# A change to a kernel

A Trainium2 kernel in raw Bass. Each change is traced through the code before it is run; then its result is given, and at the end why.

## The inputs

From the reference program:

~~~python
kernel_name = 'mk_macaron_d1_jaxref_r2_87d737'
~~~

The reference program's inputs, by name, type and shape:

~~~text
L0_attn_x: float32 [2, 4096, 512]
L0_attn_Wq: float32 [512, 512]
L0_attn_Wk: float32 [512, 512]
L0_attn_Wv: float32 [512, 512]
L0_attn_Wo: float32 [512, 512]
L0_attn_bo: float32 [512]
L0_ffn_attn_mask: bool [2048, 2048]
L0_ffn_Wg: float32 [512, 16]
L0_ffn_Wq: float32 [16, 512, 64]
L0_ffn_bq: float32 [16, 64]
L0_ffn_Wkv: float32 [16, 512, 128]
L0_ffn_bkv: float32 [16, 128]
L0_ffn_Wo: float32 [16, 64, 512]
L0_ffn_bo: float32 [512]
L0_ffn_ln_g: float32 [512]
L0_ffn_ln_b: float32 [512]
~~~

## The kernel

This version passes the check below. Parts that the changes do not touch are left out, as marked.

~~~python
from contextlib import ExitStack
import concourse.bass as bass
from concourse import mybir
P = 128
BATCH, LEN, E = 2, 4096, 512
H, D = 16, 32
QUADS = P // D
GROUPS = E // P
C = 128
CHUNKS = LEN // C
DA = D + 1
TOK = BATCH * C
EPS = 1e-5
X_UP = 64.0
TOP = 2.0 ** 14
SUM_DOWN = 2.0 ** -27
V_SCALE = 2.0 ** -11
ATTN_UP = 2.0 ** 15
# ... lines 19 to 25 left out
HI, LO = 0, 1
PASSES = ((HI, HI), (HI, LO), (LO, HI))
SLOTS = 4
STACK = 3 * D
# ... lines 30 to 33 left out
class Signal:
    def __init__(self, sem, per, by=1, base=0):
        self.sem, self.per, self.by, self.base = sem, per, by, base
    def upto(self, i, k=0):
        return self.sem, self.at(i, k)
    def at(self, i, k=0):
        return i * (self.per * self.by) + (self.base + self.by * (k + 1))
def build(nc, x, Wq, Wk, Wv, Wo, attn_bo, ln_g, ln_b, out):
    with ExitStack() as ctx:
        def sb(name, shape, dt=F32):
            return ctx.enter_context(nc.sbuf_tensor(name, shape, dt))
# ... lines 45 to 48 left out
        def sig(name, per, by=1, base=0):
            return Signal(sem(name), per, by, base)
# ... lines 51 to 53 left out
        gain = sb("gain", [P, E])
        shift = sb("shift", [P, E])
        obias = sb("obias", [P, E])
        neg_half = sb("neg_half", [P, BATCH])
        ones_row = sb("ones_row", [1, P])
        norm_max = sb("norm_max", [1, 4])
        wT = [sb(f"wT{m}", [P, 2, GROUPS, E], F16) for m in range(4)]
# ... lines 61 to 70 left out
        out_scale = sb("out_scale", [P, 1])
        X = sb("X", [P, 2, BATCH, E])
        X1 = sb("X1", [P, BATCH, E])
        X1BO = sb("X1BO", [P, 2, BATCH, E])
# ... lines 75 to 79 left out
        stat2 = sb("stat2", [P, BATCH, 2])
        var0 = sb("var0", [P, BATCH])
        var1 = sb("var1", [P, BATCH])
        var2 = sb("var2", [P, BATCH])
        rstd0 = sb("rstd0", [P, BATCH])
        rstd1 = sb("rstd1", [P, BATCH])
        rstd2 = sb("rstd2", [P, BATCH])
# ... lines 87 to 89 left out
        XT = sb("XT", [P, 2, GROUPS, TOK], F16)
        PHI = sb("PHI", [P, 4, E])
        QN = sb("QN", [P, BATCH, H, SLOTS, D], F16)
        QS = [sb(f"QS{p}", [P, H, TOK], F16) for p in range(2)]
        KS = [sb(f"KS{p}", [P, H, TOK], F16) for p in range(2)]
        KN = [sb(f"KN{p}", [P, BATCH, H, SLOTS, D], F16) for p in range(2)]
        VN = [sb(f"VN{p}", [P, BATCH, 2, H, DA], F16) for p in range(2)]
        AM = sb("AM", [P, 4, E])
        A = sb("A", [P, BATCH, 2, GROUPS, E], F16)
        wnat = [A[:, m].rearrange("p f g q -> p (f g q)").bitcast(F32).rearrange("p (c e) -> p c e", c=GROUPS)
                for m in range(2)]
        wnat += [QS[m][:].rearrange("p h t -> p (h t)").bitcast(F32).rearrange("p (c e) -> p c e", c=GROUPS)
                 for m in range(2)]
        S = sb("S", [P, BATCH, 2, WIDTH])
        SC_HI = sb("SC_HI", [P, BATCH, 2, WIDTH], F16)
        SS = sb("SS", [P, BATCH, 2, WIDTH], F16)
        DEN = sb("DEN", [P, BATCH, 2, H // 2])
        RDEN = sb("RDEN", [P, BATCH, 2, H // 2])
        ATTN = sb("ATTN", [P, BATCH, 2, E], F16)
        AT = sb("AT", [P, BATCH, 2, E], F16)
# ... lines 110 to 115 stand in the diff
        PJ = [PJ2[:, i] for i in range(2)]
        SC = [ps(f"SC{i}") for i in range(2)]
        AV2 = ps("AV", (P, 2, E))
        w_loaded = [sem(f"w_loaded{m}") for m in range(4)]
# ... lines 120 to 141 left out
        stat2_raw, stat2_done = sig("stat2_raw", 2), sig("stat2_done", 2)
        var0_done, var1_done, var2_done = sig("var0_done", 1), sig("var1_done", 1), sig("var2_done", 1)
        neg_mean_done, offset1_done = sig("neg_mean_done", 1), sig("offset1_done", 1)
        rstd0_done, rstd1_done, rstd2_done = sig("rstd0_done", 1), sig("rstd1_done", 1), sig("rstd2_done", 1)
        x1bo_done = sig("x1bo_done", 1)
        g0_done, g2_done = sig("g0_done", 2), sig("g2_done", 2)
        x_gained, x1_done, xn_done = sig("x_gained", 2), sig("x1_done", 2), sig("xn_done", 2)
        x_hi, x_lo = sig("x_hi", 2), sig("x_lo", 2)
        q_filled, q_exp, q_relu = sig("q_filled", 2), sig("q_exp", 2), sig("q_relu", 2)
        q_phi, q_hi, q_lo, q_spread = sig("q_phi", 2), sig("q_hi", 2), sig("q_lo", 2), sig("q_spread", 2)
        k_filled, k_exp, k_relu = sig("k_filled", 2), sig("k_exp", 2), sig("k_relu", 2)
        k_phi, k_hi, k_lo, k_spread = sig("k_phi", 2), sig("k_hi", 2), sig("k_lo", 2), sig("k_spread", 2)
        v_filled, v_hi, v_lo = sig("v_filled", 2), sig("v_hi", 2), sig("v_lo", 2)
        x_turned = [sig(f"x_turned{b}", 1, 16) for b in range(BATCH)]
        q_turned = [sig(f"q_turned{b}", 1, 16) for b in range(BATCH)]
        k_turned = [sig(f"k_turned{b}", 1, 16) for b in range(BATCH)]
        attn_turned = [sig(f"attn_turned{b}", 1, 16) for b in range(BATCH)]
        sc_filled, sc_masked = sig("sc_filled", 8), sig("sc_masked", 4)
        sc_copied, sc_cut = sig("sc_copied", 4), sig("sc_cut", 4)
        a_hi, a_lo = sig("a_hi", 8), sig("a_lo", 8)
        a_lo_last = sig("a_lo_last", 4)
        av_filled, den_done, rden_done, attn_done = (sig("av_filled", 4), sig("den_done", 2),
                                                     sig("rden_done", 2), sig("attn_done", 2))
        st_filled = sig("st_filled", 4)
        s_added, s_hi, s_lo = sig("s_added", 2), sig("s_hi", 2), sig("s_lo", 2)
        attn_hi, attn_lo = sig("attn_hi", 2), sig("attn_lo", 2)
# ... lines 168 to 173 stand in the diff
        NORMS = AV2[:, 0]
        spare = [SC[0], SC[1], AV2[:, 1]]
        W_BANKS = PJ + [spare[k % 3] for k in range(4 * GROUPS - 2)]
        W_REUSE = len(PJ + spare)
        class Step:
# ... lines 179 to 181 left out
            def chunk(self, ahead):
                return self.t * 2 + (self.r + ahead)
            def parity(self, ahead):
                return (self.r + ahead) % 2
            def pair(self, ahead, by):
                return self.t * by + ((self.r + ahead) // 2 + 1) * by
            def has(self, ahead):
                return not self.number or 0 <= self.chunk(ahead) < steps
            def before(self):
                if self.number and self.chunk(0) == -1:
                    return Step(0, steps + 2)
# ... lines 193 to 201 left out
        def pair_wait(eng, sems, st, ahead, by):
            eng.wait_ge(sems[st.parity(ahead)], st.pair(ahead, by))
        passed = {e: sem(f"passed_{e}") for e in ("sp", "pool", "dve", "act")}
# ... lines 205 to 208 left out
        def _(sp):
            def load_x(i):
                sp.dma_start(X[:, i], x[:, i * C:(i + 1) * C, :].rearrange("b p e -> p b e")).then_inc(x_loaded[i], 16)
            load_x(0)
            sp.dma_start(gain[:], ln_g.rearrange("(a n) -> a n", a=1).to_broadcast([P, E])).then_inc(gain_loaded, 16)
            sp.dma_start(shift[:], ln_b.rearrange("(a n) -> a n", a=1).to_broadcast([P, E])).then_inc(shift_loaded, 16)
            def load_w(j):
                m = W_ORDER[j]
                sp.dma_start(wnat[m], weights[m].rearrange("(c p) e -> p c e", p=P)).then_inc(w_loaded[m], 16)
            def load_bias():
                sp.dma_start(obias[:], attn_bo.rearrange("(a n) -> a n", a=1).to_broadcast([P, E])).then_inc(obias_loaded, 16)
# ... lines 220 to 223 left out
            def ops(st):
                s, n, f, back = st.chunk(0), st.chunk(1), st.chunk(2), st.chunk(-1)
                PROJECT, ATTEND, FRONT, FINISH = st.has(1), st.has(0), st.has(2), st.has(-1)
                class Ops:
                    def turn_x(b):
                        if not FRONT:
                            return
                        if PROJECT:
                            sp.wait_ge(*v_filled.upto(n, b))
                            stand(sp, "sp")
                        sp.wait_ge(*x_lo.upto(f, b))
# ... lines 235 to 237 left out
                    def turn_k(b):
                        if not PROJECT:
                            return
                        if FINISH:
                            sp.wait_ge(*sc_filled.upto(back, 4 * b + 3))
                            stand(sp, "sp")
                        sp.wait_ge(*k_lo.upto(n, b))
                        stand(sp, "sp")
                        sp.wait_ge(*k_spread.upto(n, b))
                        stand(sp, "sp")
                        sp.dma_start_transpose(KS[st.parity(1)][:, :, b * C:(b + 1) * C],
                                               KN[st.parity(1)][:, b].rearrange("p h s d -> p (h s d)")).then_inc(k_turned[b].sem, 16)
                    def turn_q(b):
                        if not PROJECT:
                            return
                        if FINISH:
                            sp.wait_ge(*av_filled.upto(back, 2 * b + 1))
                            stand(sp, "sp")
                        else:
                            sp.wait_ge(wT_hi, (4 if ATTEND else 3) * GROUPS)
                        sp.wait_ge(*q_lo.upto(n, b))
                        stand(sp, "sp")
                        sp.wait_ge(*q_spread.upto(n, b))
                        stand(sp, "sp")
                        sp.dma_start_transpose(QS[st.parity(1)][:, :, b * C:(b + 1) * C],
                                               QN[:, b].rearrange("p h s d -> p (h s d)")).then_inc(q_turned[b].sem, 16)
                    def turn_attn(b):
                        if not ATTEND:
                            return
                        if FINISH:
                            sp.wait_ge(*out_filled.upto(back, b))
                            stand(sp, "sp")
                        sp.wait_ge(*attn_lo.upto(s, b))
# ... lines 271 to 276 stand in the diff
                prev.turn_q(0)
                prev.turn_attn(0)
                prev.turn_q(1)
                prev.turn_attn(1)
# ... lines 281 to 298 left out
            run(sp, body)
            def closing():
                fourth, third, second = ops(Step(0, steps - 3)), ops(Step(0, steps - 2)), ops(Step(0, steps - 1))
                fourth.turn_q(0)
                fourth.turn_attn(0)
                fourth.turn_attn(1)
                fourth.turn_x(0)
                fourth.turn_x(1)
                fourth.turn_q(1)
# ... lines 308 to 319 stand in the diff
        def _(pool):
            g = nc.gpsimd
            count = [0]
            def link(ins):
                count[0] += 1
                ins.then_inc(pool_step, 1)
                pool.wait_ge(pool_step, count[0])
            g.memset(neg_half[:], -0.5)
# ... lines 328 to 338 left out
            def ops(st):
                s, n, f, back = st.chunk(0), st.chunk(1), st.chunk(2), st.chunk(-1)
                PROJECT, ATTEND, FRONT, FINISH = st.has(1), st.has(0), st.has(2), st.has(-1)
                class Ops:
                    def x1_bias():
# ... lines 344 to 348 left out
                        if FINISH:
                            pool.wait_ge(*x2_done.upto(back, 1))
                        g.tensor_tensor(X1BO[:, st.parity(1)], X1[:],
                                        obias[:].unsqueeze(1).to_broadcast([P, BATCH, E]), ALU.add).then_inc(x1bo_done.sem, 1)
                    def rstd0_of_x():
# ... lines 354 to 359 left out
                        g.tensor_scalar(var0[:], stat0[:, :, 1], 1.0 + EPS, EPS * EPS, ALU.mult, ALU.add).then_inc(var0_done.sem, 1)
                        pool.wait_ge(*var0_done.upto(f))
                        g.tensor_tensor(rstd0[:], var0[:], neg_half[:], ALU.pow).then_inc(rstd0_done.sem, 1)
                    def rstd1_of_x1():
# ... lines 364 to 370 left out
                        g.tensor_scalar(var1[:], stat1[:, :, 1], 1.0, EPS, ALU.mult, ALU.add).then_inc(var1_done.sem, 1)
                        g.tensor_tensor(neg_mean[:], stat1[:, :, 0], minus_one[:], ALU.mult).then_inc(neg_mean_done.sem, 1)
                        pool.wait_ge(*var1_done.upto(f))
                        g.tensor_tensor(rstd1[:], var1[:], neg_half[:], ALU.pow).then_inc(rstd1_done.sem, 1)
                        pool.wait_ge(*neg_mean_done.upto(f))
                        pool.wait_ge(*rstd1_done.upto(f))
                        g.tensor_tensor(offset1[:], neg_mean[:], rstd1[:], ALU.mult).then_inc(offset1_done.sem, 1)
                    def rstd2_of_x2():
                        if not FINISH:
                            return
                        if st.has(-2):
                            pool.wait_ge(*g2_done.upto(st.chunk(-2), 1))
                        pool.wait_ge(*stat2_done.upto(back, 1))
                        stand(pool, "pool")
# ... lines 385 to 397 stand in the diff
                        k = b * GROUPS + hg
                        pool.wait_ge(*sc_copied.upto(s, k // 2))
                        stand(pool, "pool")
                        am = AM[:, k % 4].rearrange("p (h q) -> p h q", h=QUADS)
                        g.affine_select(out=am, in_=am, compare_op=ALU.is_ge, fill=0.0, base=0,
                                        pattern=[[0, QUADS], [1, C]], channel_multiplier=-1).then_inc(sc_cut.sem, 1)
                    def split_a(b, hg):
                        if not ATTEND:
                            return
                        k = b * GROUPS + hg
# ... lines 408 to 480 left out
            def closing():
                fourth, third, second, last = ops(Step(0, steps - 3)), ops(Step(0, steps - 2)), ops(Step(0, steps - 1)), ops(Step(0, steps))
# ... lines 483 to 495 left out
                third.rstd2_of_x2()
# ... lines 497 to 508 left out
                third.spread_q(1)
                second.split_a(0, 0)
                third.split_s(0)
                second.split_a(0, 2)
# ... lines 513 to 521 stand in the diff
        def _(act):
            a = nc.scalar
            act.wait_ge(consts_done, 1)
            a.activation(spark[:], low_rows[:], ACT.Exp)
# ... lines 526 to 531 left out
            def w_half(j, c):
                m, k = W_ORDER[j], j * GROUPS + c
                act.wait_ge(w_scaled, j + 1)
                act.wait_ge(wT_filled, k + 1)
                a.activation(wT[m][:, HI, c], W_BANKS[k][:], ACT.Copy, scale=w_scale[:, m:m + 1]).then_inc(wT_hi, 1)
            def ops(st):
                s, n, f, back = st.chunk(0), st.chunk(1), st.chunk(2), st.chunk(-1)
                PROJECT, ATTEND, FRONT, FINISH = st.has(1), st.has(0), st.has(2), st.has(-1)
                class Ops:
                    def next_x():
                        if not st.has(4) or (st.number and st.chunk(4) < 2):
                            return
                        act.wait_ge(*x_gained.upto(f, 1))
                        stand(act, "act")
                        start = st.chunk(4) * C
                        a.dma_start(X[:, st.parity(4)], x[:, bass.ds(start, C), :].rearrange("b p e -> p b e")).then_inc(x_loaded[st.parity(4)], 16)
                    def store_y():
                        if not FINISH:
                            return
# ... lines 551 to 569 stand in the diff
                        act.wait_ge(*rstd0_done.upto(f))
                        if not PROJECT:
                            act.wait_ge(gain_scaled, 1)
                        else:
                            act.wait_ge(*x_lo.upto(n, b))
                        a.activation(TP[b][:], gain[:], ACT.Identity, bias=1.0, scale=rstd0[:, b:b + 1]).then_inc(g0_done.sem, 1)
# ... lines 576 to 590 stand in the diff
                            return
                        act.wait_ge(*offset1_done.upto(f))
                        if ATTEND:
                            act.wait_ge(*attn_lo.upto(s, b))
                        a.activation(TP[b][:], X1[:, b], ACT.Identity, bias=offset1[:, b:b + 1],
                                     scale=rstd1[:, b:b + 1]).then_inc(xn_done.sem, 1)
                    def x_half(b):
# ... lines 598 to 602 left out
                        a.activation(XH[:, b, HI], TP[b][:], ACT.Copy, scale=X_UP).then_inc(x_hi.sem, 1)
                    def exp_relu_k(b):
# ... lines 605 to 607 left out
                        if not ATTEND:
# ... lines 609 to 611 left out
                        a.activation(PHI[:, b], PJ[b], ACT.Exp, scale=inv_scale[:, 1:2]).then_inc(k_exp.sem, 1)
                        a.activation(PJ[b], PJ[b], ACT.Relu, scale=inv_scale[:, 1:2]).then_inc(k_relu.sem, 1)
                    def exp_relu_q(b):
# ... lines 615 to 621 left out
                        a.activation(PHI[:, 2 + b], PJ[b], ACT.Exp, scale=inv_scale[:, 0:1]).then_inc(q_exp.sem, 1)
                        a.activation(PJ[b], PJ[b], ACT.Relu, scale=inv_scale[:, 0:1]).then_inc(q_relu.sem, 1)
                    def q_half(b):
# ... lines 625 to 629 left out
                        a.activation(QN[:, b, :, Q_HI:Q_LO], PJ[b].rearrange("p (h d) -> p h d", d=D).unsqueeze(2).to_broadcast([P, H, Q_LO - Q_HI, D]),
                                     ACT.Copy, scale=f_scale[:, 0:1]).then_inc(q_hi.sem, 1)
                    def k_half(b):
# ... lines 633 to 637 left out
                        a.activation(KN[st.parity(1)][:, b, :, K_HI], PHI[:, b].rearrange("p (h d) -> p h d", d=D),
                                     ACT.Copy, scale=f_scale[:, 1:2]).then_inc(k_hi.sem, 1)
                    def copy_scores(b, hg):
# ... lines 641 to 648 left out
                        a.activation(AM[:, k % 4], SC[hg % 2][:], ACT.Copy, scale=SUM_DOWN).then_inc(sc_copied.sem, 1)
# ... lines 650 to 795 left out
            def closing():
                fourth, third, second, last = ops(Step(0, steps - 3)), ops(Step(0, steps - 2)), ops(Step(0, steps - 1)), ops(Step(0, steps))
                fourth.back_scale(1)
# ... lines 799 to 802 left out
                fourth.split_a(1, 2)
                fourth.split_a(1, 3)
                fourth.exp_relu_q(1)
# ... lines 806 to 811 stand in the diff
                fourth.normalise(0)
                fourth.normalise(1)
                fourth.x_half(0)
# ... lines 815 to 818 left out
                third.copy_scores(0, 3)
                third.split_a(0, 0)
                third.split_a(0, 1)
# ... lines 822 to 828 stand in the diff
                third.exp_relu_k(1)
                third.k_half(0)
                third.k_half(1)
# ... lines 832 to 840 left out
                third.split_a(1, 2)
                third.split_a(1, 3)
                third.q_half(1)
# ... lines 844 to 849 stand in the diff
                third.s_half(0)
                third.attn_half(1)
                third.v_half(1)
                third.s_half(1)
                second.split_a(1, 0)
                second.sums(0)
# ... lines 856 to 874 stand in the diff
            v = nc.vector
            count = [0]
            def link(ins):
                count[0] += 1
                ins.then_inc(dve_setup, 1)
# ... lines 880 to 887 left out
            def half_gain():
                dve.wait_ge(gain_loaded, 16)
                v.tensor_scalar(gain[:], gain[:], 0.5, None, ALU.mult).then_inc(gain_scaled, 1)
            def half_shift():
                dve.wait_ge(shift_loaded, 16)
                v.tensor_scalar(shift[:], shift[:], 0.5, None, ALU.mult).then_inc(shift_scaled, 1)
# ... lines 894 to 897 left out
            def top_norm(j):
                dve.wait_ge(norm_turned, j + 1)
                v.tensor_reduce(norm_max[:, j:j + 1], NORMS[0:1, j * P:(j + 1) * P], mybir.AxisListType.X, ALU.max).then_inc(norm_max_done, 1)
            def scale_w(j):
                m = W_ORDER[j]
                at = slice(m, m + 1)
# ... lines 904 to 907 left out
                v.tensor_scalar(w_scale[:, at], rpow2[:, at], TOP / HALF_EXP, None, ALU.mult).then_inc(w_scaled, 1)
                dve.wait_ge(w_scaled, j + 1)
            def scale_rest(j):
                m = W_ORDER[j]
                at = slice(m, m + 1)
                if m < 2:
# ... lines 914 to 916 left out
                    ins = v.tensor_scalar(f_scale[:, at], f_scale[:, at], TOP, None, ALU.mult)
                    if j == 1:
                        link(ins)
                        link(v.tensor_tensor(den_eps[:], f_scale[:, 0:1], f_scale[:, 1:2], ALU.mult))
                        ins = v.tensor_scalar(den_eps[:], den_eps[:], SUM_DOWN * ATTN_UP, EPS, ALU.mult, ALU.mult)
                    ins.then_inc(scales_done, 1)
# ... lines 923 to 927 left out
            def w_low(j, c):
                m, k = W_ORDER[j], j * GROUPS + c
                dve.wait_ge(wT_hi, k + 1)
                v.scalar_tensor_tensor(wT[m][:, LO, c], W_BANKS[k][:], w_scale[:, m:m + 1], wT[m][:, HI, c],
                                       ALU.mult, ALU.subtract).then_inc(wT_lo, 1)
            def ops(st):
                s, n, f, back = st.chunk(0), st.chunk(1), st.chunk(2), st.chunk(-1)
                PROJECT, ATTEND, FRONT, FINISH = st.has(1), st.has(0), st.has(2), st.has(-1)
                class Ops:
# ... lines 937 to 1014 left out
                    def phi_q(b):
# ... lines 1016 to 1018 left out
                        v.scalar_tensor_tensor(PJ[b], PHI[:, 2 + b], 1.0, PJ[b],
                                               ALU.min, ALU.add).then_inc(q_phi.sem, 1)
                    def low_q(b):
# ... lines 1022 to 1024 left out
                        v.scalar_tensor_tensor(QN[:, b, :, Q_LO], PJ[b].rearrange("p (h d) -> p h d", d=D), f_scale[:, 0:1],
                                               QN[:, b, :, Q_HI], ALU.mult, ALU.subtract).then_inc(q_lo.sem, 1)
                    def phi_k(b):
# ... lines 1028 to 1030 left out
                        v.scalar_tensor_tensor(PHI[:, b], PHI[:, b], 1.0, PJ[b],
                                               ALU.min, ALU.add).then_inc(k_phi.sem, 1)
                    def low_k(b):
# ... lines 1034 to 1036 left out
                        v.scalar_tensor_tensor(KN[st.parity(1)][:, b, :, K_LO], PHI[:, b].rearrange("p (h d) -> p h d", d=D), f_scale[:, 1:2],
                                               KN[st.parity(1)][:, b, :, K_HI], ALU.mult, ALU.subtract).then_inc(k_lo.sem, 1)
                    def low_v(b):
# ... lines 1040 to 1042 left out
                        v.scalar_tensor_tensor(VN[st.parity(1)][:, b, LO, :, 0:D], PJ[b].rearrange("p (h d) -> p h d", h=H),
                                               V_SCALE, VN[st.parity(1)][:, b, HI, :, 0:D],
                                               ALU.mult, ALU.subtract).then_inc(v_lo.sem, 1)
# ... lines 1046 to 1052 left out
                    def quotient(b):
# ... lines 1054 to 1056 left out
                        if FINISH and PROJECT:
                            dve.wait_ge(*y_done.upto(back, b))
                        elif PROJECT:
                            dve.wait_ge(*x1_done.upto(f, b))
                        else:
                            dve.wait_ge(*sc_masked.upto(s, BATCH * GROUPS - 1))
                        av = AV2[:, :, 0:WIDTH].rearrange("p f (h d) -> p f h d", d=DA)
                        v.tensor_tensor((TP if PROJECT else SC)[b][:].rearrange("p (f h d) -> p f h d", f=2, d=D), av[:, :, :, 0:D],
                                        RDEN[:, b].unsqueeze(3).to_broadcast([P, 2, H // 2, D]),
                                        ALU.mult).then_inc(attn_done.sem, 1)
                    def add_s(b):
                        if not (ATTEND and PROJECT):
# ... lines 1069 to 1073 left out
                        v.scalar_tensor_tensor(S[:, b], AV2[:, :, 0:WIDTH], SUM_DOWN, S[:, b],
                                               ALU.mult, ALU.add).then_inc(s_added.sem, 1)
                    def attn_low(b):
                        if not ATTEND:
                            return
                        dve.wait_ge(*attn_hi.upto(s, b))
                        v.scalar_tensor_tensor(ATTN[:, b, LO], (TP if PROJECT else SC)[b][:], ATTN_UP, ATTN[:, b, HI],
                                               ALU.mult, ALU.subtract).then_inc(attn_lo.sem, 1)
                    def add_out(b):
                        if not ATTEND:
                            return
                        dve.wait_ge(*out_filled.upto(s, b))
                        if b == 0:
# ... lines 1087 to 1092 stand in the diff
                        if not ATTEND:
                            return
                        dve.wait_ge(*x2_done.upto(s, b))
                        if FINISH:
                            dve.wait_ge(*stat2_done.upto(back, b))
                        v.bn_stats(raw2[:, b], X2[:, b]).then_inc(stat2_raw.sem, 1)
                    def out_mean(b):
                        if not ATTEND:
                            return
                        if FINISH and b == 0:
                            dve.wait_ge(*y_done.upto(back, 1))
                            dve.wait_ge(*var2_done.upto(back))
                        dve.wait_ge(*stat2_raw.upto(s, b))
                        stand(dve, "dve")
                        v.bn_aggr(stat2[:, b], raw2[:, b]).then_inc(stat2_done.sem, 1)
                    def back_gain(b):
                        if not FINISH:
                            return
                        dve.wait_ge(*stat2_done.upto(back, b))
# ... lines 1112 to 1128 stand in the diff
                        dve.wait_ge(*x2_gained.upto(back, b))
                        if b == 0 and st.has(-2):
                            dve.wait_ge(*y_stored.upto(st.chunk(-2)))
                        v.scalar_tensor_tensor(Y[:, b], TP[b][:], stat2[:, b, 0:1], shift[:],
                                               ALU.add, ALU.add).then_inc(y_done.sem, 1)
                return Ops
            def body(st):
                now, prev = ops(st), ops(st.before())
                prev.back_y(0)
# ... lines 1138 to 1146 left out
                prev.attn_low(0)
# ... lines 1148 to 1275 left out
            def closing():
                fourth, third, second, last = ops(Step(0, steps - 3)), ops(Step(0, steps - 2)), ops(Step(0, steps - 1)), ops(Step(0, steps))
# ... lines 1278 to 1322 left out
                third.back_y(1)
# ... lines 1324 to 1334 left out
                third.attn_low(1)
# ... lines 1336 to 1338 left out
                second.mask(1, 2)
                second.mask(1, 3)
                second.split_a(1, 1)
# ... lines 1342 to 1373 stand in the diff
            t_ = nc.tensor
            pe.wait_ge(consts_done, 1)
            def w_turn(j, c):
                m, k = W_ORDER[j], j * GROUPS + c
# ... lines 1378 to 1380 left out
                for o in range(GROUPS):
                    ins = t_.transpose(W_BANKS[k][:, o * P:(o + 1) * P],
                                       wnat[m][:, o, c * P:(c + 1) * P], ident[:])
                ins.then_inc(wT_filled, 1)
            def turn_norm(j):
                m = W_ORDER[j]
                pe.wait_ge(norm2_done, j + 1)
                t_.transpose(NORMS[0:1, j * P:(j + 1) * P], norm2[:, m:m + 1], ident[:]).then_inc(norm_turned, 1)
            def spread_norm(j):
                pe.wait_ge(norm_max_done, j + 1)
                t_.matmul(NORMS[:, j * P:j * P + 1], ones_row[:], norm_max[:, j:j + 1], start=True, stop=True).then_inc(norm_spread, 1)
            def ops(st):
                s, n, f, back = st.chunk(0), st.chunk(1), st.chunk(2), st.chunk(-1)
                PROJECT, ATTEND, FRONT, FINISH = st.has(1), st.has(0), st.has(2), st.has(-1)
                cur = st.parity(0)
                def project(m_, b, filled):
                    todo = [(c, w, m) for c in range(GROUPS) for w, m in PASSES]
                    for c, w, m in todo:
                        ins = t_.matmul(PJ[b], XT[:, w, c, b * C:(b + 1) * C], wT[m_][:, m, c, :],
                                        start=(c, w, m) == todo[0], stop=(c, w, m) == todo[-1])
                    ins.then_inc(filled.sem, 1)
                class Ops:
                    def project_q(b):
                        if not PROJECT:
                            return
                        if not ATTEND:
                            pe.wait_ge(wT_lo, 2 * GROUPS)
                        pe.wait_ge(*k_phi.upto(n, b))
                        project(0, b, q_filled)
                    def project_k(b):
                        if not PROJECT:
                            return
                        if not ATTEND:
                            pe.wait_ge(wT_lo, GROUPS)
                        pe.wait_ge(*x_turned[b].upto(n))
                        if FINISH:
                            pe.wait_ge(*x2_done.upto(back, b))
# ... lines 1418 to 1420 left out
                    def project_v(b):
                        if not PROJECT:
                            return
                        if not ATTEND:
                            pe.wait_ge(wT_lo, 3 * GROUPS)
                        pe.wait_ge(*q_lo.upto(n, b))
                        project(2, b, v_filled)
                    def scores(b, hg):
# ... lines 1429 to 1431 left out
                        if hg == 0:
                            if not FINISH:
                                pe.wait_ge(wT_lo, 4 * GROUPS)
# ... lines 1435 to 1443 left out
                        for h in range(QUADS):
                            head = hg * QUADS + h
                            ins = t_.matmul(SC[hg % 2][:, h * C:(h + 1) * C], KS[cur][0:STACK, head, b * C:(b + 1) * C],
                                            QS[cur][0:STACK, head, b * C:(b + 1) * C], start=True, stop=True)
                        ins.then_inc(sc_filled.sem, 1)
                    def attend(b, hf):
                        if not ATTEND:
                            return
                        if PROJECT:
                            pe.wait_ge(*a_lo.upto(s, b * GROUPS + 2 * hf + 1))
# ... lines 1454 to 1464 left out
                        for j in range(H // 2):
# ... lines 1466 to 1470 left out
                            for w, m in PASSES:
                                ins = t_.matmul(to, A[:, b, w, hg, h * C:(h + 1) * C], VN[cur][:, b, m, head, :],
                                                start=False, stop=(w, m) == PASSES[-1])
                        ins.then_inc(av_filled.sem, 1)
                    def update(b, hf):
                        if not (ATTEND and PROJECT):
                            return
                        pe.wait_ge(*attn_done.upto(s, b))
                        for j in range(H // 2):
                            head = hf * (H // 2) + j
                            stack = KN[cur][:, b, head].rearrange("p s d -> p (s d)")
                            for m in (HI, LO):
                                ins = t_.matmul(AV2[:, hf, j * DA:(j + 1) * DA], stack, VN[cur][:, b, m, head, :],
                                                start=m == HI, stop=m == LO)
                        ins.then_inc(st_filled.sem, 1)
                    def project_out(b):
                        if not ATTEND:
                            return
                        pe.wait_ge(*attn_turned[b].upto(s))
                        if PROJECT:
                            pe.wait_ge(*v_lo.upto(n, b))
                        else:
                            pe.wait_ge(*x2_done.upto(back, b))
# ... lines 1494 to 1499 stand in the diff
            def body(st):
                now, prev = ops(st), ops(st.before())
                prev.scores(1, 3)
# ... lines 1503 to 1506 left out
                prev.project_v(0)
                prev.attend(1, 0)
                prev.attend(1, 1)
                prev.project_v(1)
                now.scores(0, 0)
                now.scores(0, 1)
                prev.project_out(0)
# ... lines 1514 to 1570 left out
            def closing():
                fourth, third, second = ops(Step(0, steps - 3)), ops(Step(0, steps - 2)), ops(Step(0, steps - 1))
                fourth.scores(1, 3)
                fourth.attend(0, 1)
                fourth.project_q(1)
                fourth.update(0, 0)
                fourth.update(0, 1)
# ... lines 1578 to 1586 stand in the diff
                third.scores(0, 3)
                fourth.project_out(0)
                fourth.project_out(1)
                third.project_k(0)
# ... lines 1591 to 1601 left out
                third.project_v(0)
# ... lines 1603 to 1608 left out
                third.project_v(1)
# ... lines 1610 to 1615 left out
                second.attend(0, 1)
                second.scores(1, 3)
                third.project_out(0)
                second.attend(1, 0)
# ... lines 1620 to 1626 stand in the diff
def kernel(**inputs):
    import numpy as _np
    import concourse.bacc as _bacc
# ... lines 1630 to 1644 left out
~~~

## The check

Each version is built for the chip and then run in the instruction-level simulator with its race detector on. The run must end, and the outputs must be finite and agree with the reference within bounds. A version can fail by a data race, a semaphore race, a deadlock, NaN or inf, wrong values, a read of memory that it has not written, or a refusal by the build. The simulator fills memory that was never written with NaN and refuses most reads of bytes that still belong to an earlier tile.

## Change 1, to the kernel above

~~~diff
--- before.py
+++ after.py
@@ -110,6 +110,7 @@
         X2 = sb("X2", [P, BATCH, E])
         Y = sb("Y", [P, BATCH, E])
         raw2 = sb("raw2", [P, BATCH, 6])
+        raw2_part = sb("raw2_part", [P, 2, 6])
         wsq = AM
         TP = [ps(f"TP{i}") for i in range(2)]
         PJ2 = ps("PJ", (P, 2, E))
@@ -168,6 +169,8 @@
         out_filled, x2_done = sig("out_filled", 2), sig("x2_done", 2)
         x2_gained, y_done = sig("x2_gained", 2), sig("y_done", 2)
         y_stored = sig("y_stored", 1, 16)
+        x2_shifted, u_scaled, y_summed = sig("x2_shifted", 2), sig("u_scaled", 2), sig("y_summed", 2)
+        var2_tile, rstd2_tile, y_last = sig("var2_tile", 2), sig("rstd2_tile", 2), sig("y_last", 2)
         steps = CHUNKS
         weights = (Wq, Wk, Wv, Wo)
         W_ORDER = (1, 0, 2, 3)
@@ -271,6 +274,9 @@
                         stand(sp, "sp")
                         sp.dma_start_transpose(AT[:, b].rearrange("p f (c t) -> p (f c) t", t=C),
                                                ATTN[:, b].rearrange("p f e -> p (f e)")).then_inc(attn_turned[b].sem, 16)
+                    def store_tile(b):
+                        sp.wait_ge(*y_summed.upto(0, b))
+                        sp.dma_start(out[b, bass.ds(back * C, C), :], Y[:, b]).then_inc(y_stored.sem, 16)
                 return Ops
             def body(st):
                 now, prev = ops(st), ops(st.before())
@@ -308,12 +314,14 @@
                 fourth.turn_k(1)
                 third.turn_k(0)
                 third.turn_q(0)
-                third.turn_attn(0)
                 third.turn_k(1)
                 third.turn_q(1)
+                third.turn_attn(0)
                 third.turn_attn(1)
                 second.turn_attn(0)
                 second.turn_attn(1)
+                second.store_tile(0)
+                second.store_tile(1)
             closing()
             sp.wait_ge(y_stored.sem, y_stored.at(steps - 1, 2))
         @block.gpsimd
@@ -385,13 +393,24 @@
                         g.tensor_scalar(var2[:], stat2[:, :, 1], 1.0 + EPS, EPS * EPS, ALU.mult, ALU.add).then_inc(var2_done.sem, 1)
                         pool.wait_ge(*var2_done.upto(back))
                         g.tensor_tensor(rstd2[:], var2[:], neg_half[:], ALU.pow).then_inc(rstd2_done.sem, 1)
+                    def x2_shift(b):
+                        pool.wait_ge(*x_gained.upto(back, b))
+                        pool.wait_ge(*x2_done.upto(back, b if ATTEND else 2 * b))
+                        g.tensor_tensor(X[:, st.parity(-1), b], X2[:, b], shift[:], ALU.add).then_inc(x2_shifted.sem, 1)
                     def rstd2_of_tile(b):
-                        if b == 0 and st.has(-2):
+                        end = back - (steps - 2)
+                        if ATTEND:
                             pool.wait_ge(*g2_done.upto(st.chunk(-2), 1))
+                        else:
+                            pool.wait_ge(*u_scaled.upto(0, b))
                         pool.wait_ge(*stat2_done.upto(back, b))
-                        g.tensor_scalar(var2[:, b:b + 1], stat2[:, b, 1:2], 1.0 + EPS, EPS * EPS, ALU.mult, ALU.add).then_inc(var2_done.sem, 1)
-                        pool.wait_ge(*var2_done.upto(back, b))
-                        g.tensor_tensor(rstd2[:, b:b + 1], var2[:, b:b + 1], neg_half[:, b:b + 1], ALU.pow).then_inc(rstd2_done.sem, 1)
+                        g.tensor_scalar(var2[:, b:b + 1], stat2[:, b, 1:2], 1.0 + EPS, EPS * EPS, ALU.mult, ALU.add).then_inc(var2_tile.sem, 1)
+                        pool.wait_ge(*var2_tile.upto(end, b))
+                        g.tensor_tensor(rstd2[:, b:b + 1], var2[:, b:b + 1], neg_half[:, b:b + 1], ALU.pow).then_inc(rstd2_tile.sem, 1)
+                    def sum_y(b):
+                        pool.wait_ge(*u_scaled.upto(0, b))
+                        pool.wait_ge(*x2_shifted.upto(0, b))
+                        g.tensor_tensor(Y[:, b], Y[:, b], X[:, st.parity(-1), b], ALU.add).then_inc(y_summed.sem, 1)
                     def cut(b, hg):
                         if not (ATTEND and PROJECT):
                             return
@@ -513,9 +532,16 @@
                 third.split_s(1)
                 second.split_a(1, 0)
                 second.split_a(1, 2)
-                second.rstd2_of_x2()
                 third.x1_bias()
+                second.x2_shift(0)
+                second.rstd2_of_tile(0)
+                second.x2_shift(1)
+                second.rstd2_of_tile(1)
+                second.sum_y(0)
+                second.sum_y(1)
+                last.x2_shift(0)
                 last.rstd2_of_tile(0)
+                last.x2_shift(1)
                 last.rstd2_of_tile(1)
             closing()
         @block.scalar
@@ -551,19 +577,14 @@
                         act.wait_ge(*y_done.upto(back, 1))
                         stand(act, "act")
                         a.dma_start(out[:, bass.ds(back * C, C), :].rearrange("b p e -> p b e"), Y[:]).then_inc(y_stored.sem, 16)
-                    def back_scale_part(h):
-                        half = slice(h * E // 2, (h + 1) * E // 2)
-                        act.wait_ge(*rstd2_done.upto(back, 1))
-                        act.wait_ge(*attn_lo.upto(back, 1))
-                        act.wait_ge(*y_done.upto(st.chunk(-2), 1))
-                        a.activation((TP[1], SC[0])[h][:, half], gain[:, half], ACT.Identity, bias=1.0, scale=rstd2[:, 1:2]).then_inc(g2_done.sem, 1)
-                    def store_part(h):
-                        half = slice(h * E // 2, (h + 1) * E // 2)
-                        act.wait_ge(*y_done.upto(back, 1 + h))
-                        a.dma_start(out[1, bass.ds(back * C, C), half], Y[:, 1, half]).then_inc(y_stored.sem, 16)
-                    def store_tile(b):
-                        act.wait_ge(*y_done.upto(back, b))
-                        a.dma_start(out[b, bass.ds(back * C, C), :], Y[:, b]).then_inc(y_stored.sem, 16)
+                    def scale_u(b):
+                        act.wait_ge(*x2_gained.upto(back, b))
+                        act.wait_ge(*rstd2_tile.upto(0, b))
+                        act.wait_ge(*y_stored.upto(st.chunk(-2)))
+                        a.activation(Y[:, b], TP[b][:], ACT.Copy, scale=rstd2[:, b:b + 1]).then_inc(u_scaled.sem, 1)
+                    def store_last(b):
+                        act.wait_ge(*y_last.upto(0, b))
+                        a.dma_start(out[b, bass.ds(back * C, C), :], X[:, st.parity(-1), b]).then_inc(y_stored.sem, 16)
                     def front_scale(b):
                         if not FRONT:
                             return
@@ -576,15 +597,11 @@
                     def back_scale(b):
                         if not FINISH:
                             return
-                        act.wait_ge(*rstd2_done.upto(back, 0 if ATTEND else b))
+                        act.wait_ge(*rstd2_done.upto(back))
                         if FRONT:
                             act.wait_ge(*x1_done.upto(f, b))
-                        elif PROJECT:
+                        else:
                             act.wait_ge(*x_lo.upto(n, b))
-                        else:
-                            act.wait_ge(*attn_lo.upto(back, b))
-                            if not ATTEND:
-                                act.wait_ge(*y_done.upto(st.chunk(-2), b))
                         a.activation(TP[b][:], gain[:], ACT.Identity, bias=1.0, scale=rstd2[:, b:b + 1]).then_inc(g2_done.sem, 1)
                     def normalise(b):
                         if not FRONT:
@@ -806,6 +823,7 @@
                 fourth.attn_half(0)
                 fourth.q_half(1)
                 fourth.v_half(0)
+                fourth.store_y()
                 fourth.sums(1)
                 fourth.k_half(1)
                 fourth.attn_half(1)
@@ -822,7 +840,6 @@
                 third.split_a(0, 2)
                 fourth.s_half(1)
                 third.split_a(0, 3)
-                fourth.store_y()
                 third.exp_relu_k(0)
                 third.back_scale(0)
                 third.back_scale(1)
@@ -844,6 +861,7 @@
                 second.split_a(0, 0)
                 second.split_a(0, 1)
                 third.sums(1)
+                third.store_y()
                 third.v_half(0)
                 second.split_a(0, 2)
                 second.split_a(0, 3)
@@ -856,19 +874,13 @@
                 second.split_a(1, 1)
                 second.split_a(1, 2)
                 second.split_a(1, 3)
-                third.store_y()
                 second.attn_half(0)
                 second.sums(1)
                 second.attn_half(1)
-                second.back_scale(0)
-                second.back_scale(1)
-                second.store_y()
-                last.back_scale(0)
-                last.back_scale_part(0)
-                last.back_scale_part(1)
-                last.store_tile(0)
-                last.store_part(0)
-                last.store_part(1)
+                second.scale_u(0)
+                second.scale_u(1)
+                last.store_last(0)
+                last.store_last(1)
             closing()
         @block.vector
         def _(dve):
@@ -1087,6 +1099,8 @@
                             dve.wait_ge(*x1bo_done.upto(s))
                         if FINISH:
                             dve.wait_ge(*x2_gained.upto(back, b))
+                            if not PROJECT:
+                                dve.wait_ge(*x2_shifted.upto(0, b))
                         v.scalar_tensor_tensor(X2[:, b], PJ[b], out_scale[:], X1BO[:, st.parity(0), b],
                                                ALU.mult, ALU.add).then_inc(x2_done.sem, 1)
                     def out_stats(b):
@@ -1112,17 +1126,35 @@
                         dve.wait_ge(*g2_done.upto(back, b))
                         v.scalar_tensor_tensor(TP[b][:], X2[:, b], stat2[:, b, 0:1], TP[b][:],
                                                ALU.subtract, ALU.mult).then_inc(x2_gained.sem, 1)
-                    def back_gain_part(h):
+                    def add_out_part(h):
                         half = slice(h * E // 2, (h + 1) * E // 2)
-                        dve.wait_ge(*stat2_done.upto(back, 1))
-                        dve.wait_ge(*g2_done.upto(back, 1 + h))
-                        v.scalar_tensor_tensor((TP[1], SC[0])[h][:, half], X2[:, 1, half], stat2[:, 1, 0:1], (TP[1], SC[0])[h][:, half],
+                        dve.wait_ge(*out_filled.upto(s, 1 + h))
+                        dve.wait_ge(*x1bo_done.upto(s))
+                        dve.wait_ge(*x2_gained.upto(back, 1))
+                        dve.wait_ge(*x2_shifted.upto(0, 1))
+                        v.scalar_tensor_tensor(X2[:, 1, half], PJ[1][:, half], out_scale[:], X1BO[:, st.parity(0), 1, half],
+                                               ALU.mult, ALU.add).then_inc(x2_done.sem, 1)
+                    def out_stats_part(h):
+                        half = slice(h * E // 2, (h + 1) * E // 2)
+                        dve.wait_ge(*x2_done.upto(s, 1 + h))
+                        v.bn_stats(raw2_part[:, h], X2[:, 1, half]).then_inc(stat2_raw.sem, 1)
+                    def out_mean_tile(b):
+                        dve.wait_ge(*stat2_raw.upto(s, 2 * b))
+                        dve.wait_ge(*x2_gained.upto(back, b))
+                        dve.wait_ge(*var2_tile.upto(0, b))
+                        v.bn_aggr(stat2[:, b], raw2_part[:] if b else raw2[:, 0]).then_inc(stat2_done.sem, 1)
+                    def gain_u(b):
+                        dve.wait_ge(*stat2_done.upto(back, b))
+                        if not ATTEND:
+                            dve.wait_ge(*u_scaled.upto(0, b))
+                        v.scalar_tensor_tensor(TP[b][:], X2[:, b], stat2[:, b, 0:1], gain[:],
                                                ALU.subtract, ALU.mult).then_inc(x2_gained.sem, 1)
-                    def back_y_part(h):
-                        half = slice(h * E // 2, (h + 1) * E // 2)
-                        dve.wait_ge(*x2_gained.upto(back, 1 + h))
-                        v.scalar_tensor_tensor(Y[:, 1, half], (TP[1], SC[0])[h][:, half], stat2[:, 1, 0:1], shift[:, half],
-                                               ALU.add, ALU.add).then_inc(y_done.sem, 1)
+                    def last_y(b):
+                        dve.wait_ge(*x2_gained.upto(back, b))
+                        dve.wait_ge(*x2_shifted.upto(1, b))
+                        dve.wait_ge(*rstd2_tile.upto(1, b))
+                        at = X[:, st.parity(-1), b]
+                        v.scalar_tensor_tensor(at, TP[b][:], rstd2[:, b:b + 1], at, ALU.mult, ALU.add).then_inc(y_last.sem, 1)
                     def back_y(b):
                         if not FINISH:
                             return
@@ -1342,32 +1374,30 @@
                 second.reciprocals(0)
                 second.quotient(0)
                 second.split_a(1, 3)
+                second.attn_low(0)
                 third.add_out(0)
-                second.attn_low(0)
+                third.out_stats(0)
+                third.out_mean(0)
                 second.reciprocals(1)
                 second.quotient(1)
-                third.out_stats(0)
+                second.gain_u(0)
                 second.attn_low(1)
                 third.add_out(1)
                 third.out_stats(1)
-                third.out_mean(0)
                 third.out_mean(1)
-                second.back_gain(0)
-                second.back_gain(1)
-                second.back_y(0)
-                second.back_y(1)
+                second.gain_u(1)
                 second.add_out(0)
                 second.out_stats(0)
-                second.add_out(1)
-                second.out_mean(0)
-                second.out_stats(1)
-                second.out_mean(1)
-                last.back_gain(0)
-                last.back_gain_part(0)
-                last.back_gain_part(1)
-                last.back_y(0)
-                last.back_y_part(0)
-                last.back_y_part(1)
+                second.out_mean_tile(0)
+                second.add_out_part(0)
+                second.out_stats_part(0)
+                last.gain_u(0)
+                second.add_out_part(1)
+                second.out_stats_part(1)
+                second.out_mean_tile(1)
+                last.gain_u(1)
+                last.last_y(0)
+                last.last_y(1)
             closing()
         @block.tensor
         def _(pe):
@@ -1494,6 +1524,15 @@
                         todo = [(c, w, m) for c in range(GROUPS) for w, m in PASSES]
                         for c, w, m in todo:
                             ins = t_.matmul(PJ[b], AT[:, b, w, c * C:(c + 1) * C], wT[3][:, m, c, :],
+                                            start=(c, w, m) == todo[0], stop=(c, w, m) == todo[-1])
+                        ins.then_inc(out_filled.sem, 1)
+                    def project_out_part(b, h):
+                        half = slice(h * E // 2, (h + 1) * E // 2)
+                        pe.wait_ge(*attn_turned[b].upto(s))
+                        pe.wait_ge(*x2_done.upto(back, b))
+                        todo = [(c, w, m) for c in range(GROUPS) for w, m in PASSES]
+                        for c, w, m in todo:
+                            ins = t_.matmul(PJ[b][:, half], AT[:, b, w, c * C:(c + 1) * C], wT[3][:, m, c, half],
                                             start=(c, w, m) == todo[0], stop=(c, w, m) == todo[-1])
                         ins.then_inc(out_filled.sem, 1)
                 return Ops
@@ -1578,9 +1617,9 @@
                 fourth.project_v(0)
                 fourth.attend(1, 0)
                 fourth.attend(1, 1)
-                fourth.project_v(1)
                 third.scores(0, 0)
                 third.scores(0, 1)
+                fourth.project_v(1)
                 fourth.update(1, 0)
                 fourth.update(1, 1)
                 third.scores(0, 2)
@@ -1620,7 +1659,8 @@
                 second.attend(1, 1)
                 third.project_out(1)
                 second.project_out(0)
-                second.project_out(1)
+                second.project_out_part(1, 0)
+                second.project_out_part(1, 1)
             closing()
 _INS = ['L0_attn_x', 'L0_attn_Wq', 'L0_attn_Wk', 'L0_attn_Wv', 'L0_attn_Wo', 'L0_attn_bo', 'L0_ffn_ln_g', 'L0_ffn_ln_b']
 _OUTS = [((BATCH, LEN, E), 'float32')]
~~~

### Trace

1. The hunks, in order.
- New SBUF `raw2_part` [P, 2, 6].
- New signals `x2_shifted`, `u_scaled`, `y_summed`, `var2_tile`, `rstd2_tile`, `y_last`, two increments per index.
- SP: new `store_tile` (`Y[:, b]` to `out`, waits on `y_summed`); `third.turn_attn(0)` moved after `turn_q(1)`; two stores appended.
- Pool: new `x2_shift` (writes `X[:, parity(-1), b]`) and `sum_y` (updates `Y`); `rstd2_of_tile` moved to the new signals; closing rewritten.
- ACT: part functions removed; `scale_u` (reads `TP[b]`, writes `Y`) and `store_last` added; `back_scale` waits trimmed; two `store_y` calls moved earlier.
- DVE: `add_out` gains a wait; new `add_out_part`, `out_stats_part`, `out_mean_tile`, `gain_u`, `last_y`; closing reordered.
- PE: new `project_out_part` into halves of `PJ[b]`; `fourth.project_v(1)` moved; last `project_out(1)` split in two.

2. Numbers. `steps` is 32, so fourth, third, second and last have s = 29, 30, 31, 32 and back = 28, 29, 30, 31. Second has ATTEND and FINISH only; last has FINISH only. `upto(i, k)` is `i*per*by + by*(k+1)`. `parity(-1)` is 0 for second and 1 for last.

3. The PSUM tile `PJ`. `PJ2 = ps("PJ", (P, 2, E))` with E = 512 is filled by matmuls, which write fp32 on trn2. `PJ[1]` is thus 512 fp32 columns, 2048 bytes on 128 partitions, which is one bank. Half 0 is columns 0 to 255 and half 1 is columns 256 to 511 of that same bank, on all four quadrants.

4. PE's tail. `second.project_out_part(1, 0)` waits on `attn_turned[1]` for chunk 31 and on `x2_done.upto(30, 1)` = 62. It issues 4 × 3 = 12 matmuls and raises `out_filled`. Chunks 0 to 30 give 62, `second.project_out(0)` gives 63, part 0 gives 64 and part 1 gives 65. `project_out_part(1, 1)` has the same two waits, already met, so its 12 matmuls follow at once. Its `start=True` clears written-bits over the whole bank but leaves data, and half 0 is already complete since matmuls finish in order, so the values in half 0 survive.

5. DVE's read of that bank. `add_out_part(0)` waits `out_filled.upto(s, 1 + h)` = 62 + 2 = 64, then reads `PJ[1][:, half]`, columns 0 to 255. Does anything keep this read apart from PE's writes of half 1? The value 64 is reached before part 1's matmuls complete. Its other waits are `x1bo_done` for chunk 31, `x2_gained` ≥ 62 and `x2_shifted` ≥ 2; none of these depends on `out_filled` reaching 65. The DVE instructions in front are `second.add_out(0)` (waits on 63), `out_stats(0)` and `out_mean_tile(0)`, and their printed waits name nothing later than 63 on PE. In the other direction, part 1 on PE waits for `x2_done` ≥ 62 only, while `add_out_part(0)` raises it to 64. Neither side waits for the other.

6. The Trainium skill, "PSUM — Partial Sum Buffer", states that a TensorE write and a VectorE access on one bank and quadrant collide even at disjoint columns, and that guarding must go by bank, not by address. The removed code respected this: its halves went to `(TP[1], SC[0])[h]`, two different PSUM tensors. The new code puts both halves in `PJ[1]`. The DVE read of half 0 and the PE writes of half 1 are unordered accesses to one bank, a bank conflict. `add_out_part(1)` waits on 65 and is ordered after all PE writes.

7. `TP[b]` in `gain_u`. `second.gain_u(0)` writes `TP[0]` after `stat2_done` ≥ 61. Earlier users of `TP[0]` are `third.quotient(0)`, ACT's `attn_half` and `third.attn_low(0)`. `stat2_done` 61 follows `x2_done` 61, which follows `out_filled` 61, `attn_turned[0]` for chunk 30 and `attn_lo`, so those reads are complete. `third.back_y(0)` also reads `TP[0]`; its position is in lines left out. Second's quotient goes to `SC`, as PROJECT is false. `last.gain_u(b)` waits on `u_scaled` b+1, which closes ACT's read. Pool never touches `TP`: `x2_shift` and `sum_y` use `X`, `X2`, `shift` and `Y`, all SBUF, so the operands are legal. `last_y` has one PSUM input.

8. Counts. `x2_done`: 63 from `second.add_out(0)`, 64 and 65 from the parts. `last.x2_shift(b)` waits `upto(31, 2*b)` = 63 and 65, matching. `stat2_raw` reaches 63, 64, 65, and `out_mean_tile(b)` waits 63 and 65. `stat2_done` is 63 and 64, as `last.rstd2_of_tile` and `last.gain_u` require. `var2_tile` and `rstd2_tile` take `end` = 0 then 1, values 1 to 4, and `last_y(b)` waits 3 and 4. `x2_gained` gives 61, 62 for second and 63, 64 for last. `rstd2_of_tile` for second waits `g2_done.upto(29, 1)` = 60, supplied by `third.back_scale`. All agree.

9. `y_stored`. Stores for chunks 0 to 29 give 480. Two SP tile stores and two ACT last stores bring it to 544. The final wait is `at(31, 2)` = 496 + 48 = 544. `scale_u` waits `upto(29)` = 480, before any of those four can issue: the SP stores need `y_summed`, which follows `u_scaled`, and the ACT stores sit behind `scale_u`. The moved `third.store_y()` waits on `y_done` 60, and back_y's wait on `y_stored` orders it after the store of chunk 28.

10. Cycles. DVE `second.add_out(0)` needs `x2_shifted` 1, which needs `x2_done` 61, issued earlier on DVE. `add_out_part` needs `x2_shifted` 2, behind Pool's `rstd2_of_tile(0)`, which needs `stat2_done` 61. `last.gain_u(0)` needs `u_scaled` 1, which needs `x2_gained` 61, `rstd2_tile` 1 and, in ACT's order, `second.attn_half(1)`, fed by `second.quotient(1)`, also earlier. Pool's `sum_y` and last calls need `u_scaled`, `x2_done` 63/65 and `stat2_done` 63/64; DVE needs Pool's last calls only in `last_y`. The printed lines form no cycle. Whether the moved `store_y`, `turn_attn(0)` and `project_v(1)` cross a wait depends on closing lines left out.

11. SBUF reuse. `x2_shift` writes `X[:, 0, b]` after `x_gained` for chunk 30 and `X[:, 1, b]` after chunk 31; `next_x` loads nothing past chunk 31. `third.out_mean(b)` overwrites `stat2` after `y_done` 60 and `var2_done` 30 for b = 0. `out_mean_tile` waits on `x2_gained` and `var2_tile`, covering both readers of the old `stat2`. `raw2_part` is written by both `out_stats_part` calls before the wait on 65. `rstd2` is rewritten by last only after `u_scaled`.

12. Values. The old form is (x − m)(1 + g·r) + m + shift = x + shift + (x − m)·g·r. The new form is (x − m)·g·r + (x + shift), the same quantity. `shift` and `gain` are the halved tiles in both.

13. Weighing. The counts, the arithmetic and the SBUF orderings close. One fault stands: `add_out_part(0)` reads bank `PJ[1]` on `out_filled` 64 while `project_out_part(1, 1)` writes the other half of that bank, with no semaphore in either direction. The lack of order holds on every schedule, and the natural timing overlaps the two. A deadlock from the reordered closings is possible only through omitted lines and ranks below. The expected first failure is a PSUM bank conflict reported as a data race in the closing section.

Verdict before the run: it fails with a data race (chance of passing: 20 in 100).

### Result

The version failed with a data race.

~~~text
PsumBankConflict: PSUM bank conflict (core 0): DVE READ(PJ) and the earlier PE WRITE(PJ) both use PSUM bank 3, partitions 0-31, and nothing orders them: the earlier instruction is PE instruction #10260 and engine DVE is only synchronized with PE instructions through #10248.
Prior Instruction I-8035 :  PE Matmult out=[dt.float32@PJ_set+768:[[1024, 128], [1, 256]]] in=[dt.float16@wT3_set+1792:[[4096, 128], [1, 256]], dt.float16@AT_set+1920:[[2048, 128], [1, 128]]] start_tensor_calc=False stop_tensor_calc=True tile_size=(128, 128) tile_position=(0, 0)  update:S[out_filled]++1
Current Instruction I-4263 : DVE TensorScalarPtr wait:S[x2_shifted]>=2 out=[dt.float32@X2_set+512:[[1024, 128], [1, 256]]] in=[dt.float32@PJ_set+512:[[1024, 128], [1, 256]], dt.float32@out_scale_set:[[1, 128], [1, 1]], dt.float32@X1BO_set+1536:[[2048, 128], [1, 256]]] op0=AluOpType.mult reverse0=False op1=AluOpType.add reverse1=False apply_transpose=False is_tensor_scalar_addr=False is_scalar_tensor_tensor=True is_tensor_tensor_scan=False negate_second_output=False  update:S[x2_done]++1
~~~

## Trying a fix

Steps 5 and 6 found this fault: the PE write at `PJ_set+768` is `project_out_part(1, 1)`, the DVE read at `PJ_set+512` is `add_out_part(0)`, both in bank 3. Half 1 needs another bank; `SC[0]` is free once chunk 31's attention is turned.

~~~diff
--- before.py
+++ after.py
@@ -1133,5 +1133,5 @@
                         dve.wait_ge(*x2_gained.upto(back, 1))
                         dve.wait_ge(*x2_shifted.upto(0, 1))
-                        v.scalar_tensor_tensor(X2[:, 1, half], PJ[1][:, half], out_scale[:], X1BO[:, st.parity(0), 1, half],
+                        v.scalar_tensor_tensor(X2[:, 1, half], (PJ[1], SC[0])[h][:, half], out_scale[:], X1BO[:, st.parity(0), 1, half],
                                                ALU.mult, ALU.add).then_inc(x2_done.sem, 1)
                     def out_stats_part(h):
@@ -1533,5 +1533,5 @@
                         todo = [(c, w, m) for c in range(GROUPS) for w, m in PASSES]
                         for c, w, m in todo:
-                            ins = t_.matmul(PJ[b][:, half], AT[:, b, w, c * C:(c + 1) * C], wT[3][:, m, c, half],
+                            ins = t_.matmul((PJ[b], SC[0])[h][:, half], AT[:, b, w, c * C:(c + 1) * C], wT[3][:, m, c, half],
                                             start=(c, w, m) == todo[0], stop=(c, w, m) == todo[-1])
                         ins.then_inc(out_filled.sem, 1)
~~~

Half 1 is written and read in `SC[0]`, so DVE can read half 0 from `PJ[1]` meanwhile. The wait on `attn_turned[1]` follows `attn_lo` 64, which covers `quotient(0)`, `attn_half(0)` and `attn_low(0)` on `SC[0]`. No count or space changes. The remaining risk is a second fault in the closing section, behind the first, such as an order that rests on left-out lines; the printed waits make a pass more likely. Chance of passing: 79 in 100.

The patched version passed the check.

The pass confirms that no reported conflict or deadlock remains with half 1 in `SC[0]`; the patched version was not run on a chip. The patch cures the fault: the matmul and its reader now use another bank, and no wait was added. It keeps the split and the overlap of DVE's half 0 with PE's half 1, and takes no new PSUM. The printed code shows no second place to mend.

## Why change 1 failed

The deciding rule comes from the Trainium skill, "PSUM — Partial Sum Buffer": two engines on one bank and quadrant must be ordered even at disjoint columns. Before the change `project_out` filled the whole bank before its one increment, which `add_out` awaited. On a chip (not run) the same page gives `PSUM_COLLISION`, status 1004, and mostly wrong reads when the accesses overlap.

The trace in hindsight. Step 5 decided it: the wait on `out_filled` 64 covers part 0 only, and PE's wait on `x2_done` 62 does not cover `add_out_part(0)`. Step 6 supplied the bank rule. Step 9 is false for `scale_u(1)`: `store_tile(0)` needs only `u_scaled` 1 by way of `sum_y(0)`, so it can issue before the wait in `scale_u(1)`. This is harmless, because the store's increment is ordered after the 480 that the wait counts, which `scale_u(0)` has already awaited. Steps 7 and 10 rested in part on left-out lines: the position of `third.back_y(0)` and the moved `store_y`, `turn_attn(0)` and `project_v(1)`. The patched version changes only the two bank lines, so it keeps those orderings, and it ran to the end in the simulator without deadlock or reported race; that settles nothing about the chip.

To carry over. When a matmul output is split into column halves so that a reader can start on the first half, compute which PSUM bank each half occupies. If both share a bank and quadrant, the reader's wait must cover the second half's matmuls too, or those matmuls must wait for the read of the first half, or the halves need separate banks or quadrants.
